# A change to a kernel

A Trainium2 kernel in raw Bass. Each change is traced through the code before it is run; then its result is given, and at the end why.

## The kernel

This version passes the check below. Parts that the changes do not touch are left out, as marked.

~~~python
from contextlib import ExitStack
import concourse.bass as bass
from concourse import mybir
F32 = mybir.dt.float32
F32R = mybir.dt.float32r
BF16 = mybir.dt.bfloat16
I32 = mybir.dt.int32
U8 = mybir.dt.uint8
ALU = mybir.AluOpType
ACT = mybir.ActivationFunctionType
AX = mybir.AxisListType
P = 128
NB = 8
D = 512
DC = D // P
# ... lines 16 to 18 left out
class Shared:
    pass
def symbolic(b):
# ... lines 22 to 38 stand in the diff
    Q, KB, VE = s.Q, s.KB, s.VE
    sem = s.sem
    q_packed = sem(name + "_q_packed")
    kb_ready = sem(name + "_kb_ready")
    s_ready = sem(name + "_s_ready")
    s_taken = sem(name + "_s_taken")
    max_split = sem(name + "_max_split")
    max_turned = sem(name + "_max_turned")
# ... lines 47 to 52 stand in the diff
    hi_done = sem(name + "_hi_done")
    def s_tile(j):
        return j * PER // 4, j * PER % 4
# ... lines 56 to 66 left out
    def dve_max(dve, b, p, j):
# ... lines 68 to 74 left out
        if j == J - 1:
# ... lines 76 to 81 left out
            nc.vector.tensor_tensor(s.m8[:, :, :, 1, 0:HL], s.mx[:, :, :, 0:HL], s.m8[:, :, :, 0, 0:HL],
                                    ALU.subtract).then_inc(max_split, 1)
    def pe_max_turn(pe, b):
        pe.wait_ge(max_split, b + 1)
        if symbolic(b) or b:
            pe.wait_ge(s.v_done, b + 2 if symbolic(b) else min(b + 2, NB))
# ... lines 88 to 107 left out
    def act_exp(act, b, h, g):
        j = 4 * h + g
        act.wait_ge(t_ready, b * J + j + 1)
        if h >= 2 and g == 0:
            act.wait_ge(pv_done, b * HL + h - 1)
        nc.scalar.activation(s.PT[:, j % 8, :], s.ps[:, 2 + j % 2, :], ACT.Exp, scale=scale).then_inc(exp_done, 1)
    def pe_values(pe, b, p, h):
        pe.wait_ge(exp_done, b * J + 4 * h + 4)
        if h == 0:
            pe.wait_ge(msg_done, b)
# ... lines 118 to 132 stand in the diff
    s.J = J
    with nc.Block() as block:
        @block.sync
        def _(sp):
            load(sp, 0, 0)
# ... lines 138 to 147 stand in the diff
            def slot(b, p):
                if has_after(b, 2):
# ... lines 150 to 155 stand in the diff
            s.front.pool_rstd(pool, NB - 2, 0)
            s.front.pool_rstd(pool, NB - 1, 1)
        @block.tensor
        def _(pe):
            prep.pe_queries(pe, 0, 0)
            prep.pe_keys(pe, 0, 0)
# ... lines 162 to 185 left out
        def _(act):
# ... lines 187 to 191 left out
            def slot(b, p):
                for h in range(HL):
                    for g in range(4):
                        act_exp(act, b, h, g)
                        if h == HL // 2 - 1 and g == 1 and has_after(b, 2):
                            prep.act_context(act, b + 2, p)
                            prep.act_queries(act, b + 2, p)
# ... lines 199 to 204 stand in the diff
            prep.dve_queries(dve, 0, 0)
            prep.dve_keys(dve, 0, 0)
            for j in range(J):
                dve_max(dve, 0, 0, j)
            prep.dve_queries(dve, 1, 1)
            prep.dve_keys(dve, 1, 1)
# ... lines 211 to 223 left out
def linked(engine, semaphore):
    count = [0]
    def link(instruction):
        count[0] += 1
        instruction.then_inc(semaphore, 1)
        engine.wait_ge(semaphore, count[0])
    return link
def setup(nc, s, t):
    x_in = [s.sem(f"x_in{b}") for b in range(NB)]
    w_in = s.sem("l0_w_in")
    fold_ready, fold_taken = s.sem("l0_fold_ready"), s.sem("l0_fold_taken")
    chain, stats, moments, rstd, bn_chain, bn_rstd, eps_added = (s.sem(n) for n in ("setup_chain", "ln0_stats", "ln0_moments", "ln0_rstd", "bn_chain", "bn_rstd", "eps_added"))
# ... lines 236 to 240 left out
    with nc.Block() as block:
        @block.sync
        def _(sp):
            for b in range(NB):
                sp.dma_start(s.X[:, b, :], t["x"][b]).then_inc(x_in[b], 16)
        @block.scalar
        def _(act):
            for to, of in loads:
                act.dma_start(to, of).then_inc(w_in, 16)
        @block.gpsimd
        def _(pool):
            nc.gpsimd.memset(s.ones[:, :], 1.0).then_inc(s.ones_ready, 1)
            nc.gpsimd.memset(s.eps[:, :], LN_EPS).then_inc(s.ones_ready, 1)
            nc.gpsimd.memset(s.minus_half[:, :], -0.5).then_inc(s.ones_ready, 1)
            nc.gpsimd.memset(s.VE[:, :, :, :, :], 0.0).then_inc(s.ones_ready, 1)
            pool.wait_ge(w_in, 16 * len(loads))
# ... lines 257 to 260 left out
            pool.wait_ge(moments, NB)
            nc.gpsimd.tensor_scalar(s.var_eps[:, :], s.mv[:, :, 1], LN_EPS, None, ALU.add).then_inc(eps_added, 1)
# ... lines 263 to 265 left out
        def _(pe):
            pe.wait_ge(w_in, 16 * len(loads))
            pe.wait_ge(s.ones_ready, CONSTANTS)
            for c in range(DC):
                nc.tensor.matmul(s.ps[:, 0, 0:1], s.proj[:, c, :], s.ones[:, 0:1], start=(c == 0), stop=(c == DC - 1))
            for c in range(DC):
                nc.tensor.matmul(s.ps[:, 1, 0:P], s.ones[:, :], s.proj[:, c, :], start=(c == 0), stop=(c == DC - 1))
            nc.tensor.matmul(s.ps[:, 2, 0:256], s.wm0, s.w1m0, start=True, stop=True)
            for h in range(2):
                last = nc.tensor.matmul(s.ps[:, 3, h:h + 1], s.w1m0[:, h * P:(h + 1) * P], s.cols0[:, 6:7], start=(h == 0), stop=(h == 1), skip_group_check=True)
            last.then_inc(fold_ready, 1)
# ... lines 277 to 282 stand in the diff
                nc.vector.tensor_copy(s.KB[96:128, p, :, :], s.neg[96:128, :, :]).then_inc(fold_taken, 1)
            dve.wait_ge(fold_ready, 1)
            nc.vector.tensor_copy(s.colsum[:, :], s.ps[:, 0, 0:1]).then_inc(fold_taken, 1)
# ... lines 286 to 288 left out
            dve.wait_ge(bn_rstd, 1)
            link(nc.vector.tensor_tensor(s.bn[:, 2:4], s.bn[:, 0:2], c[:, 8:10], ALU.mult))
            link(nc.vector.tensor_tensor(s.bn[:, 4:6], c[:, 16:18], s.ps[:, 3, 0:2], ALU.add))
# ... lines 292 to 304 stand in the diff
def linear_attention_of_channels(nc, s, t):
    sem = s.sem
    ct_in, c_ready, c_taken = (sem("l0_ct_in0"), sem("l0_ct_in1")), sem("l0_c_ready"), sem("l0_c_taken")
# ... lines 308 to 310 left out
    h_ready, relu_done, o_ready, res_done = sem("l0_h_ready"), sem("l0_relu_done"), sem("l0_o_ready"), sem("l0_res_done")
    A, B = s.A, s.B
    ps = s.ps
    fe = s.front
    def load(sp, b, p):
# ... lines 316 to 318 left out
    class prep:
# ... lines 320 to 340 left out
        def act_context(act, b, p):
# ... lines 342 to 344 left out
            nc.scalar.activation(s.C[:, :], ps[:, B, 0:P], ACT.Copy).then_inc(c_taken, 1)
# ... lines 346 to 352 left out
        def dve_queries(dve, b, p):
            dve.wait_ge(qhi_done, b + 1)
            nc.vector.scalar_tensor_tensor(s.QL[:, :], ps[:, A, :], s.cols0[:, 0:1], s.QH[:, :].bitcast(F32), ALU.add, ALU.subtract).then_inc(qlo_done, 1)
        @staticmethod
        def dve_keys(dve, b, p):
# ... lines 358 to 367 left out
            nc.vector.tensor_tensor(s.KH[32:64, :, :], s.KF[32:64, :, :], s.KH[32:64, :, :], ALU.subtract).then_inc(kx_done, 1)
            dve.wait_ge(v_ready, b + 1)
            nc.vector.scalar_tensor_tensor(s.VS[:, :], s.bk0_row, s.colsum[:, 0:1], ps[:, A, 0:P], ALU.mult, ALU.add).then_inc(v_done, 1)
        @staticmethod
        def pool(pool, b, p):
            spread(nc, s, pool, b, p, 4, s.mask4, kx_done, v_done)
        @staticmethod
        def sp(sp, b, p):
            pack_queries(nc, s, sp, b, p, qlo_done)
    class tail:
# ... lines 378 to 386 left out
        def pe(pe, b, p):
# ... lines 388 to 393 left out
            last.then_inc(o_ready, 1)
        @staticmethod
        def act(act, b, p):
            act.wait_ge(o_ready, b)
            for h in range(2):
                act.wait_ge(h_ready, 2 * b + h + 1)
                nc.scalar.activation(s.H[:, h, :], ps[:, 2 + h, :], ACT.Relu, bias=s.bn[:, 10 + h:11 + h], scale=s.bn[:, 2 + h:3 + h]).then_inc(relu_done, 1)
        @staticmethod
        def dve(dve, b, p):
            dve.wait_ge(o_ready, b + 1)
            fe.before_write(dve, b, res_done)
# ... lines 405 to 411 stand in the diff
    if has_before(b, 2):
        pool.wait_ge(s.t_ready, (b - 1) * s.J)
    for g in range(4):
        if g == 3:
            pool.wait_ge(v_done, b + 1)
            if has_before(b, 2):
                pool.wait_ge(s.pv_done, (b - 1) * HL)
# ... lines 419 to 422 left out
        last = nc.gpsimd.tensor_copy(s.VE[:, p, :, h, h * W:(h + 1) * W], s.VS[:, :].rearrange("p (g h d) -> p g h d", g=4, h=HL)[:, :, h, :])
    last.then_inc(s.kb_ready, 1)
def pack_queries(nc, s, sp, b, p, qlo_done):
# ... lines 426 to 429 left out
    for g in range(4):
        for quadrant, part in enumerate((s.QH, s.QH, s.QL)):
            sp.dma_start(s.Q[32 * quadrant:32 * quadrant + 32, p, g, :].bitcast(F32),
                         part[32 * g:32 * g + 32, :].bitcast(F32)).then_inc(s.q_packed, 16)
class Front:
    def __init__(self, nc, s):
        self.nc, self.s, self.base, self.mbase = nc, s, 0, 0
        sem = s.sem
        self.stats, self.moments, self.eps_added, self.rstd = (sem("fe_" + n) for n in ("stats", "moments", "eps_added", "rstd"))
        self.xn_ready = sem("fe_xn_ready")
        self.turned = sem("fe_turned")
        self.ready = sem("fe_xnT_ready")
    def before_write(self, dve, b, written):
        n = self.mbase + b
        if has_before(b, 1):
            dve.wait_ge(written, b)
            dve.wait_ge(self.stats, n - 1)
        if has_before(b, 2) or self.mbase:
            dve.wait_ge(self.rstd, n - 2)
    def after_write(self, b, p):
        if has_before(b, 1):
            self.dve_stats(b - 1, 1 - p)
        if has_before(b, 2):
            self.dve_moments(p)
    def dve_stats(self, b, p):
        self.nc.vector.bn_stats(self.s.mstats[:, p, :], self.s.X[:, b, :]).then_inc(self.stats, 1)
    def dve_moments(self, p):
        self.nc.vector.bn_aggr(self.s.mmv[:, p, :], self.s.mstats[:, p, :]).then_inc(self.moments, 1)
    def dve_last_moments(self, dve, written):
# ... lines 459 to 462 left out
        dve.wait_ge(self.stats, n - 1)
        self.dve_moments(0)
        dve.wait_ge(self.stats, n)
        self.dve_moments(1)
    def late_waits(self, dve, b, written):
        if has_before(b, 2):
            dve.wait_ge(written, b - 1)
            dve.wait_ge(self.moments, self.mbase + b - 3)
# ... lines 471 to 473 left out
    def late_before_write(self, dve, b):
        if has_before(b, 2):
            dve.wait_ge(self.stats, self.mbase + b - 1)
# ... lines 477 to 486 left out
    def dve_all_moments(self, dve, written):
        for b in range(NB):
            dve.wait_ge(written, b + 1)
            if b >= 2:
                dve.wait_ge(self.moments, self.mbase + b - 1)
            self.dve_stats(b, b % 2)
            dve.wait_ge(self.stats, self.mbase + b + 1)
# ... lines 494 to 496 left out
    def pool_rstd(self, pool, b, p):
        s, n, g = self.s, self.mbase + b, self.nc.gpsimd
        pool.wait_ge(self.moments, n + 1)
        g.tensor_tensor(s.var_eps[:, p:p + 1], s.mmv[:, p, 1:2], s.eps[:, 0:1], ALU.add).then_inc(self.eps_added, 1)
        g.tensor_copy(s.mean[:, b, :], s.mmv[:, p, 0:1])
        pool.wait_ge(self.eps_added, n + 1)
        g.tensor_tensor(s.rstd[:, b, :], s.var_eps[:, p:p + 1], s.minus_half[:, 0:1], ALU.pow).then_inc(self.rstd, 1)
    def dve_normalise(self, dve, b, p):
        s, n = self.s, self.base + b
        if has_before(b, 2):
            dve.wait_ge(self.turned, n - 1)
        self.nc.vector.tensor_scalar(s.xn[:, p, :], s.X[:, b, :], s.mean[:, b, :], s.rstd[:, b, :], ALU.subtract, ALU.mult
                                     ).then_inc(self.xn_ready, 1)
    def pe_turn(self, pe, b, p, bank=0):
        s, n = self.s, self.base + b
        pe.wait_ge(self.xn_ready, n + 1)
        pe.wait_ge(self.ready, n)
# ... lines 514 to 641 stand in the diff
    sem = s.sem
    w_in, mt_ready, mt_taken, g_ready, g_taken, v_ready, v_taken, step = (sem("fa_" + n) for n in (
        "w_in", "mt_ready", "mt_taken", "g_ready", "g_taken", "v_ready", "v_taken", "step"))
# ... lines 645 to 647 left out
    with nc.Block() as block:
        @block.sync
        def _(sp):
            for to, of in loads:
                sp.dma_start(to, of).then_inc(w_in, 16)
        @block.tensor
        def _(pe):
            pe.wait_ge(w_in, 16 * len(loads))
# ... lines 656 to 667 left out
            nc.tensor.matmul(s.ps[:, 7, 8:9], s.ones[:, :], s.bqk[:, 0:1], start=True, stop=True).then_inc(v_ready, 1)
            pe.wait_ge(mt_taken, DC)
            for n in range(2 * DC):
# ... lines 671 to 675 left out
                last.then_inc(g_ready, 1)
            pe.wait_ge(v_taken, 4)
            for h in range(2):
# ... lines 679 to 681 left out
                last.then_inc(g_ready, 1)
        @block.scalar
        def _(act):
            for y in range(DC):
                act.wait_ge(mt_ready, y + 1)
                nc.scalar.activation(MT[:, y, :], s.ps[:, y, :], ACT.Copy).then_inc(mt_taken, 1)
        @block.vector
        def _(dve):
            dve.wait_ge(w_in, 16 * len(loads))
            nc.vector.tensor_tensor(s.bqk[:, 4:8], s.cols1[:, 0:4], s.cols1[:, 4:8], ALU.mult).then_inc(step, 1)
            dve.wait_ge(step, 1)
            nc.vector.tensor_reduce(s.bqk[:, 0:1], s.bqk[:, 4:8], AX.X, ALU.add).then_inc(v_taken, 1)
# ... lines 694 to 701 left out
            for n in range(2 * DC):
                x, h = divmod(n, 2)
                dve.wait_ge(g_ready, n + 1)
# ... lines 705 to 708 left out
def context_attention(nc, s, name, KT, R, scale):
    sem = s.sem
    fe = s.front
    s_ready, r_added, max_done, neg_done, e_done, et_ready, et_taken, den_done, o_ready, res_done = (sem(name + n) for n in (
        "_s_ready", "_r_added", "_max", "_neg", "_e", "_et_ready", "_et_taken", "_den", "_o_ready", "_res"))
    SC, OUT, ET = (1, 2), (4, 5), 3
    with nc.Block() as block:
        @block.gpsimd
        def _(pool):
            slots(pool, lambda b, p: fe.pool_rstd(pool, b, p))
# ... lines 719 to 748 left out
        def _(act):
# ... lines 750 to 754 left out
            def take(b, p):
                act.wait_ge(fe.turned, fe.base + b + 1)
                if has_before(b, 2):
                    act.wait_ge(s_ready, b - 1)
                nc.scalar.activation(s.xnT[:, p, :, :].rearrange("p c t -> p (c t)"), s.ps[:, 0, :], ACT.Copy).then_inc(fe.ready, 1)
# ... lines 760 to 818 left out
def dense(nc, s, name, W, AG, bias, out=None):
    sem = s.sem
    fe = s.front
    y_ready, ag_ready, ag_taken, bias_done, res_done = (sem(name + n) for n in ("_y", "_ag", "_ag_taken", "_bias", "_res"))
    with nc.Block() as block:
        if out is not None:
            @block.sync
            def _(sp):
                with sp.Fori(0, NB) as b:
                    sp.wait_ge(res_done, b + 1)
                    sp.dma_start(out[b], s.X[:, b, :]).then_inc(s.x_out, 16)
                sp.wait_ge(s.x_out, 16 * NB)
        @block.gpsimd
        def _(pool):
            def slot(b, p):
                pool.wait_ge(fe.xn_ready, fe.base + b + 1)
                nc.gpsimd.tensor_tensor(s.X[:, b, :], s.X[:, b, :], bias, ALU.add).then_inc(bias_done, 1)
            if bias is not None:
                slots(pool, slot)
# ... lines 838 to 858 left out
        def _(act):
            def take(b, p):
                act.wait_ge(fe.turned, fe.base + b + 1)
                if has_before(b, 2):
                    act.wait_ge(y_ready, b - 1)
                nc.scalar.activation(s.xnT[:, p, :, :].rearrange("p c t -> p (c t)"), s.ps[:, 0, :], ACT.Copy).then_inc(fe.ready, 1)
            def slot(b, p):
                if AG is not None:
                    act.wait_ge(ag_ready, b + 1)
                    nc.scalar.activation(s.AGS[:, b, :], s.ps[:, 3 + p, 0:160], ACT.Copy).then_inc(ag_taken, 1)
                if has_after(b, 2):
                    take(b + 2, p)
# ... lines 871 to 886 left out
def expert_gates(nc, s, t):
    E, GH, R = 8, 32, 16
    CAPACITY = int(3.0 * NB * P / E)
    step, var_ready, rstd_ready, gap_ready, exp_ready, mine_ready, all_ready = (s.sem("eg_" + n) for n in (
# ... lines 891 to 895 left out
    first = row[:, 360:368].unsqueeze(1).broadcast_to([P, NB, E])
# ... lines 897 to 941 left out
        def _(pool):
            pool.wait_ge(var_ready, 1)
            nc.gpsimd.tensor_tensor(sm[:, 4, :], sm[:, 3, :], s.minus_half[:, :], ALU.pow).then_inc(rstd_ready, 1)
        @block.scalar
        def _(act):
            act.wait_ge(gap_ready, 1)
            nc.scalar.activation(sm[:, 9, :], sm[:, 8, :], ACT.Exp).then_inc(exp_ready, 1)
        @block.tensor
        def _(pe):
            pe.wait_ge(gap_ready, 1)
            nc.tensor.matmul(s.ps[:, 7, 0:16], s.ones[:, :], s.gcount[:, :, :].rearrange("p k e -> p (k e)"), start=True, stop=True).then_inc(all_ready, 1)
    fe = s.front
    tw_ready, tw_turned, tw_taken, y_ready, res_done = (s.sem("ex_" + n) for n in ("tw", "turned", "taken", "y", "res"))
    with nc.Block() as block:
# ... lines 956 to 974 left out
        def _(pool):
            slots(pool, lambda b, p: fe.pool_rstd(pool, b, p))
        @block.tensor
        def _(pe):
            def turn(b, p):
                pe.wait_ge(tw_ready, b + 1)
                if has_before(b, 2):
                    pe.wait_ge(tw_taken, b - 1)
                nc.tensor.transpose(s.ps[:, p, 0:P], s.tw[:, p, :], s.ident).then_inc(tw_turned, 1)
# ... lines 984 to 994 left out
            def slot(b, p):
                act.wait_ge(tw_turned, b + 1)
                if has_before(b, 2):
                    act.wait_ge(y_ready, b - 1)
                nc.scalar.activation(s.twT[:, p, :], s.ps[:, p, 0:P], ACT.Copy).then_inc(tw_taken, 1)
            slots(act, slot)
    fe.mbase += NB
def grouped_query_attention(nc, s, t):
    sem = s.sem
    ct_in, w_in = (sem("l2_ct_in0"), sem("l2_ct_in1")), sem("l2_w_in")
    xn_ready, xt_ready, xt_taken, q_ready, qhi_done, qlo_done, kr_ready, khi_done, kx_done, v_ready, v_done = (sem("l2_" + n) for n in (
        "xn", "xt_ready", "xt_taken", "q_ready", "qhi", "qlo", "kr_ready", "khi", "kx", "v_ready", "v_done"))
    o_ready, res_done = sem("l2_o_ready"), sem("l2_res")
    cleared = sem("l2_cleared")
    A, B, ps, fe = s.A, s.B, s.ps, s.front
# ... lines 1010 to 1012 left out
        def _(sp):
            for to, of in loads:
                sp.dma_start(to, of).then_inc(w_in, 16)
        @block.gpsimd
        def _(pool):
            nc.gpsimd.memset(s.VE[:, :, :, :, :], 0.0).then_inc(cleared, 1)
        @block.vector
        def _(dve):
            nc.vector.memset(s.Q[96:128, :, :, :].bitcast(F32), 0.0).then_inc(cleared, 1)
            dve.wait_ge(w_in, 16 * len(loads))
            for p in range(2):
                nc.vector.tensor_copy(s.KB[96:128, p, :, :], s.neg[96:128, :, :]).then_inc(cleared, 1)
    def load(sp, b, p):
# ... lines 1026 to 1088 left out
        def pool(pool, b, p):
            spread(nc, s, pool, b, p, 2, s.mask2, kx_done, v_done)
        @staticmethod
        def sp(sp, b, p):
            pack_queries(nc, s, sp, b, p, qlo_done)
# ... lines 1094 to 1108 left out
        def act(act, b, p):
            pass
# ... lines 1111 to 1118 left out
def routed_ffn(nc, s, t):
    E, R = 16, 8
    sem = s.sem
    fe = s.front
    step, log_done = sem("rf_step"), sem("rf_log")
    w_in = sem("rf_w_in")
    (y_open, y_ready, zl_ready, l_done, max_done, neg_done, exp_done, c_done, sum_done, inv_done, alpha_done, zw_done, z_turned, z_taken,
     bias_done, res_done) = (sem("rf_" + n) for n in ("y_open", "y", "zl", "l", "max", "neg", "exp", "c", "sum", "inv", "alpha", "zw", "turned", "taken", "bias", "res"))
# ... lines 1127 to 1131 left out
        def _(sp):
            for to, of in loads:
                sp.dma_start(to, of).then_inc(w_in, 16)
        @block.scalar
        def _(act):
            act.wait_ge(step, 1)
            nc.scalar.activation(s.ladj[:, 1, :], s.ladj[:, 0, :], ACT.Ln).then_inc(log_done, 1)
# ... lines 1139 to 1151 left out
    with nc.Block() as block:
        @block.gpsimd
        def _(pool):
            def slot(b, p):
                pool.wait_ge(fe.xn_ready, fe.base + b + 1)
                nc.gpsimd.tensor_tensor(s.X[:, b, :], s.X[:, b, :], s.rows2[:, 0:512], ALU.add).then_inc(bias_done, 1)
                if has_before(b, 2):
                    fe.pool_rstd(pool, b - 2, p)
# ... lines 1160 to 1163 left out
        def _(pe):
            def turn(b, p):
                pe.wait_ge(zw_done, b + 1)
                pe.wait_ge(z_taken, b)
                nc.tensor.transpose(s.ps[:, 5, 0:P], s.zw[:, p, :], s.ident).then_inc(z_turned, 1)
# ... lines 1169 to 1195 left out
        def _(act):
            def take(b, p):
                act.wait_ge(fe.turned, fe.base + b + 1)
                if has_before(b, 2):
                    act.wait_ge(y_open, b - 1)
                nc.scalar.activation(s.xnT[:, p, :, :].rearrange("p c t -> p (c t)"), s.ps[:, 0, :], ACT.Copy).then_inc(fe.ready, 1)
# ... lines 1202 to 1267 left out
def dequantise(nc, s, t):
    LANES = 0x11111111
    w_in, step, bit_step, code_done, hot_done, added, turned, taken = (s.sem("dq_" + n) for n in ("w_in", "step", "bit", "code", "hot", "added", "turned", "taken"))
    with nc.Block() as block:
        @block.sync
        def _(sp):
            sp.dma_start(s.qw[:, :, :], t["qw"]).then_inc(w_in, 16)
            sp.dma_start(s.lut[:, :, :], t["lut4"].rearrange("(c p) v -> p c v", p=P)).then_inc(w_in, 16)
        @block.vector
        def _(dve):
# ... lines 1278 to 1289 left out
            for o in range(DC):
                for k in range(16):
                    if n >= 2:
                        dve.wait_ge(added, n - 1)
                    v.tensor_scalar(s.hot[:, n % 2, :], s.codef[:, o, :], float(k), s.lut[:, o, k:k + 1], ALU.is_equal, ALU.mult).then_inc(hot_done, 1)
# ... lines 1295 to 1308 left out
        def _(pe):
            for o in range(DC):
# ... lines 1311 to 1315 left out
                last.then_inc(turned, 1)
        @block.scalar
        def _(act):
            for o in range(DC):
                act.wait_ge(turned, o + 1)
                nc.scalar.activation(s.WL[:, :, o * P:(o + 1) * P], s.ps[:, o % 2, :].rearrange("p (c o) -> p c o", c=DC), ACT.Copy).then_inc(taken, 1)
def build(nc, t, out, stop=99):
    s = Shared()
    with ExitStack() as top:
        def sb_in(stack):
            return lambda name, shape, dt=F32: stack.enter_context(nc.sbuf_tensor(name, shape, dt))
        sb = sb_in(top)
        s.retired, s.current = [], []
        def sem(name):
            handle = nc.alloc_semaphore(name=name)
            s.current.append(handle)
            return handle
        s.sem = sem
        s.X = sb("X", [P, NB, D])
        s.ident = sb("ident", [P, P])[:]
        s.ident_bf = sb("ident_bf", [P, P], BF16)
        s.ones = sb("ones", [P, P])
        s.ones_blk = {4: sb("ones4", [P, 4, 32])[:], 2: sb("ones2", [P, 2, 32])[:]}
# ... lines 1339 to 1344 left out
        s.stats = sb("stats", [P, NB, 6])
        s.mv = sb("mv", [P, NB, 2])
        s.rstd = sb("rstd", [P, NB, 1])
        s.xn = sb("xn", [P, 2, D])
# ... lines 1349 to 1354 stand in the diff
            s.Q = sb("Q" + tag, [P, 2, 4, 512], F32R)
            s.KB = sb("KB" + tag, [P, 2, 4, HL * P], F32R)
            s.VE = sb("VE" + tag, [P, 2, 4, HL, 32])
# ... lines 1358 to 1366 left out
        with ExitStack() as phase:
# ... lines 1368 to 1375 left out
            s.cols0 = sb("cols0", [P, 18])[:]
            s.bk0_row = sb("bk0_row", [P, P])[:]
# ... lines 1378 to 1383 stand in the diff
        s.retired, s.current = s.current, []
# ... lines 1385 to 1403 stand in the diff
        s.E, s.EWT, s.SR = sb("E", [P, 2, P]), sb("EWT", [P, 2, P]), sb("SR", [P, 2, P])
        s.smax, s.negm, s.den, s.rd = (sb(n, [P, 2]) for n in ("smax", "negm", "den", "rd"))
        if stop >= 2:
            with ExitStack() as phase:
                sb = sb_in(phase)
                s.wq1, s.wk1, s.mt1 = (sb(n, [P, DC, D]) for n in ("wq1", "wk1", "mt1"))
# ... lines 1410 to 1413 left out
        def load_all(loads):
            with nc.Block() as block:
# ... lines 1416 to 1418 left out
                def _(sp):
                    for to, of in loads:
                        sp.dma_start(to, of).then_inc(done, 16)
                    sp.wait_ge(done, 16 * len(loads))
# ... lines 1423 to 1463 left out
        with nc.Block() as block:
            @block.sync
            def _(sp):
                sp.dma_start(out.rearrange("b p d -> p b d"), s.X[:, :, :]).then_inc(s.x_out, 16)
                sp.wait_ge(s.x_out, 16)
def lay_out(inputs):
    import numpy as np
    a = {k: np.asarray(v) for k, v in inputs.items()}
    cont = np.ascontiguousarray
    m = {}
    m["x"] = a["x"]
    m["ctxT"] = cont(a["ctx_4096"].transpose(0, 2, 1))
    m["ident"] = np.eye(P, dtype=np.float32)
    chan = np.array([d * 16 + 4 * g + h for g in range(4) for h in range(4) for d in range(8)])
    m["wq0"] = cont(a["L0_xattn_to_q_w"].T[:, chan])
    m["wk0"] = cont(a["L0_xattn_to_k_w"].T[:, chan])
# ... lines 1480 to 1487 stand in the diff
    m["ctx"] = cont(a["ctx_4096"].transpose(1, 0, 2))
    by_chunk = lambda w: cont(w.reshape(DC, P, -1).transpose(1, 0, 2))
    m["w1f"] = by_chunk(a["L1_ffn_weight"].T)
    m["ag1"] = by_chunk(np.concatenate([a["L1_ffn_lora_A"].transpose(1, 0, 2).reshape(D, P), a["L1_ffn_gw1"].T], axis=1))
    m["lB1"] = a["L1_ffn_lora_B"].reshape(P, D)
    m["rows1"] = np.concatenate([a["L1_ffn_gb1"], a["L1_ffn_ln_gamma"], a["L1_ffn_ln_beta"], a["L1_ffn_gw2"].reshape(-1),
# ... lines 1494 to 1512 left out
    m["cols0"] = cont(np.concatenate([
        a["L0_xattn_to_q_b"][chan][:, None], np.tile(bk.reshape(4, 32).T, (4, 1)), np.zeros((P, 1), np.float32),
# ... lines 1515 to 1517 left out
    for HL in (4, 2):
# ... lines 1519 to 1522 left out
        m[f"ones{HL}"] = cont(np.tile(eye[:, head][None], (P, 1, 1)))
# ... lines 1524 to 1540 left out
~~~

## The check

Each version is built for the chip and then run in the instruction-level simulator with its race detector on. The run must end, and the outputs must be finite and agree with the reference within bounds. A version can fail by a data race, a semaphore race, a deadlock, NaN or inf, wrong values, a read of memory that it has not written, or a refusal by the build. The simulator fills memory that was never written with NaN and refuses most reads of bytes that still belong to an earlier tile.

## Change 1, to the kernel above

~~~diff
--- before.py
+++ after.py
@@ -22,17 +22,22 @@
     return not isinstance(b, int)
 def has_before(b, n):
     return symbolic(b) or b >= n
-def has_after(b, n):
-    return symbolic(b) or b + n < NB
-def slots(engine, slot):
+def has_after(b, n, of=NB):
+    return symbolic(b) or b + n < of
+def slots(engine, slot, n=NB):
     slot(0, 0)
     slot(1, 1)
-    with engine.Fori(1, NB // 2 - 1) as i:
+    with engine.Fori(1, n // 2 - 1) as i:
         for p in range(2):
             slot(2 * i + p, p)
-    slot(NB - 2, 0)
-    slot(NB - 1, 1)
-def packed_attention(nc, s, name, HL, scale, load, prep, tail):
+    slot(n - 2, 0)
+    slot(n - 1, 1)
+class NoSide:
+    @staticmethod
+    def sp(sp, b, p):
+        pass
+    pool = act = sp
+def packed_attention(nc, s, name, HL, scale, load, prep, tail, side=NoSide):
     J = 4 * HL
     W = P * HL
     PER = 512 // W
@@ -47,6 +52,7 @@
     max_rows = sem(name + "_max_rows")
     t_ready = sem(name + "_t_ready")
     exp_done = sem(name + "_exp_done")
+    den_done = sem(name + "_den_done")
     pv_done = sem(name + "_pv_done")
     rden_done = sem(name + "_rden_done")
     msg_done = sem(name + "_msg_done")
@@ -118,15 +124,17 @@
             pe.wait_ge(tail.written, b)
         for g in range(4):
             w = s.PT[:, (4 * h + g) % 8, :]
-            nc.tensor.matmul(s.ps[32 * g:32 * g + 32, 4, :], VE[:, p, g, h, :], w, start=(h == 0), stop=(h == HL - 1))
+            last = nc.tensor.matmul(s.ps[32 * g:32 * g + 32, 5, :], s.ones_blk[HL][:, h, :], w, start=(h == 0), stop=(h == HL - 1))
+        last.then_inc(den_done, 1)
         for g in range(4):
             w = s.PT[:, (4 * h + g) % 8, :]
-            last = nc.tensor.matmul(s.ps[32 * g:32 * g + 32, 5, :], s.ones_blk[HL][:, h, :], w, start=(h == 0), stop=(h == HL - 1))
+            last = nc.tensor.matmul(s.ps[32 * g:32 * g + 32, 4, :], VE[:, p, g, h, :], w, start=(h == 0), stop=(h == HL - 1))
         last.then_inc(pv_done, 1)
     def dve_normalise(dve, b):
-        dve.wait_ge(pv_done, (b + 1) * HL)
+        dve.wait_ge(den_done, (b + 1) * HL)
         nc.vector.reciprocal(s.rden[:, :], s.ps[:, 5, :]).then_inc(rden_done, 1)
         dve.wait_ge(rden_done, b + 1)
+        dve.wait_ge(pv_done, (b + 1) * HL)
         tail.wait_msg_free(dve, b)
         nc.vector.tensor_tensor(s.msg[:, :], s.ps[:, 4, :], s.rden[:, :], ALU.mult).then_inc(msg_done, 1)
     s.q_packed, s.kb_ready, s.msg_done, s.max_rows, s.pv_done, s.t_ready, s.hi_done = q_packed, kb_ready, msg_done, max_rows, pv_done, t_ready, hi_done
@@ -138,10 +146,13 @@
             load(sp, 1, 1)
             prep.sp(sp, 0, 0)
             prep.sp(sp, 1, 1)
+            side.sp(sp, 0, 0)
             def slot(b, p):
                 if has_after(b, 2):
                     load(sp, b + 2, p)
                     prep.sp(sp, b + 2, p)
+                if has_after(b, 1):
+                    side.sp(sp, b + 1, 1 - p)
             slots(sp, slot)
         @block.gpsimd
         def _(pool):
@@ -150,6 +161,7 @@
                     prep.pool(pool, b + 2, p)
                 if has_before(b, 2):
                     s.front.pool_rstd(pool, b - 2, p)
+                side.pool(pool, b, p)
             prep.pool(pool, 0, 0)
             prep.pool(pool, 1, 1)
             slots(pool, slot)
@@ -199,6 +211,7 @@
                 if has_after(b, 1):
                     act_max_rows(act, b + 1, 1 - p)
                 tail.act(act, b, p)
+                side.act(act, b, p)
             slots(act, slot)
         @block.vector
         def _(dve):
@@ -277,6 +290,12 @@
         @block.vector
         def _(dve):
             link = linked(dve, bn_chain)
+            for b in range(NB):
+                dve.wait_ge(x_in[b], 16)
+                nc.vector.bn_stats(s.stats[:, b, :], s.X[:, b, :]).then_inc(stats, 1)
+            for b in range(NB):
+                dve.wait_ge(stats, b + 1)
+                nc.vector.bn_aggr(s.mv[:, b, :], s.stats[:, b, :]).then_inc(moments, 1)
             dve.wait_ge(w_in, 16 * len(loads))
             nc.vector.tensor_copy(s.ident_bf[:, :], s.ident).then_inc(fold_taken, 1)
             for p in range(2):
@@ -292,13 +311,6 @@
             link(nc.vector.tensor_tensor(s.bn[:, 6:8], s.bn[:, 4:6], c[:, 12:14], ALU.subtract))
             link(nc.vector.tensor_tensor(s.bn[:, 8:10], s.bn[:, 6:8], s.bn[:, 2:4], ALU.mult))
             link(nc.vector.tensor_tensor(s.bn[:, 10:12], s.bn[:, 8:10], c[:, 10:12], ALU.add))
-            for b in range(NB):
-                dve.wait_ge(x_in[b], 16)
-            for b in range(NB):
-                nc.vector.bn_stats(s.stats[:, b, :], s.X[:, b, :]).then_inc(stats, 1)
-            for b in range(NB):
-                dve.wait_ge(stats, b + 1)
-                nc.vector.bn_aggr(s.mv[:, b, :], s.stats[:, b, :]).then_inc(moments, 1)
             dve.wait_ge(rstd, 1)
             with dve.Fori(0, NB) as b:
                 nc.vector.tensor_scalar(s.XN[:, b, :], s.X[:, b, :], s.mv[:, b, 0:1], s.rstd[:, b, :], ALU.subtract, ALU.mult).then_inc(chain, 1)
@@ -405,7 +417,34 @@
             nc.vector.scalar_tensor_tensor(s.X[:, b, :], ps[:, 5, :], s.cols0[:, 7:8], s.X[:, b, :], ALU.add, ALU.add).then_inc(res_done, 1)
             fe.after_write(b, p)
     s.v_done = v_done
-    packed_attention(nc, s, "l0", 4, 8 ** -0.5, load, prep, tail)
+    packed_attention(nc, s, "l0", 4, 8 ** -0.5, load, prep, tail, distances(nc, s, t))
+PAIRS = 7
+def distances(nc, s, t):
+    w_in = [s.sem(f"bw_in{p}") for p in range(2)]
+    diff_done, abs_done = s.sem("bw_diff"), s.sem("bw_abs")
+    class side:
+        @staticmethod
+        def sp(sp, b, p):
+            if not has_after(b, 1):
+                return
+            if has_before(b, 2):
+                sp.wait_ge(abs_done, 3 * (b - 1))
+            sp.dma_start(s.SW[:, p, :, :, :], t["w"][b]).then_inc(w_in[p], 16)
+            sp.dma_start(s.SB[:, p, :, :, :], t["base"][b]).then_inc(w_in[p], 16)
+        @staticmethod
+        def pool(pool, b, p):
+            if has_after(b, 1):
+                pool.wait_ge(w_in[p], 16 * (b - p) + 32)
+                nc.gpsimd.tensor_tensor(s.SW[:, p, :, :, :], s.SW[:, p, :, :, :], s.SB[:, p, :, :, :], ALU.subtract).then_inc(diff_done, 1)
+        @staticmethod
+        def act(act, b, p):
+            if has_after(b, 1):
+                act.wait_ge(diff_done, b + 1)
+                for m in range(3):
+                    if m or not isinstance(b, int) or b:
+                        act.wait_ge(abs_done, 3 * b + m)
+                    nc.scalar.activation(s.wscr[:, :, :], s.SW[:, p, :, m, :], ACT.Abs, accum_out=s.wabs[:, b, m:m + 1]).then_inc(abs_done, 1)
+    return side
 def spread(nc, s, pool, b, p, HL, mask, kx_done, v_done):
     W = 32 // HL
     pool.wait_ge(kx_done, b + 1)
@@ -514,128 +553,174 @@
         for c in range(DC):
             last = self.nc.tensor.transpose(s.ps[:, bank, c * P:(c + 1) * P], s.xn[:, p, c * P:(c + 1) * P], s.ident)
         last.then_inc(self.turned, 1)
-def binary_weights(nc, s, t):
-    N = 7168
-    PART = 1792
-    K = N // PART
+def binary_gated_ffn(nc, s, t):
     sem = s.sem
-    base_in = [sem(f"bw_base_in{m}") for m in range(3)]
-    w_in = [sem(f"bw_w_in{q}") for q in range(2)]
-    diff_done, sign_done, sums_done, total_done, coeff_done = (sem("bw_" + n) for n in ("diff", "sign", "sums", "total", "coeff"))
+    fe = s.front
+    I = 2 * PAIRS
+    names = ("g_ready", "u_ready", "silu_done", "h_done", "o_ready", "out_ready", "res_done", "xlo_done", "sums_done", "total_done",
+             "coeff_done", "diff_done", "sign_done", "wp_done", "whi_done", "wlo_done", "hhi_done", "hlo_done")
+    (g_ready, u_ready, silu_done, h_done, o_ready, out_ready, res_done, xlo_done, sums_done, total_done,
+     coeff_done, diff_done, sign_done, wp_done, whi_done, wlo_done, hhi_done, hlo_done) = (sem("ff_" + n) for n in names)
+    w_in = [sem(f"ff_w_in{p}") for p in range(2)]
+    ps = s.ps
+    def part(tile, first, p):
+        return tile[:, p, 0:2, :] if first == 0 else tile[:, p, 0, :]
+    def step(first, j):
+        return j if first == 0 else I + j
+    def sp_load(sp, first, i, p):
+        for to, of in ((s.RW, t["w"]), (s.RB, t["base"])):
+            sp.dma_start(part(to, first, p), of[i][:, p, 0:2, :] if first == 0 else of[i][:, p, 2, :]).then_inc(w_in[p], 16)
+    def pool_diff(pool, first, j, p):
+        pool.wait_ge(w_in[p], 16 * (step(first, j) - p) + 32)
+        nc.gpsimd.tensor_tensor(part(s.RW, first, p), part(s.RW, first, p), part(s.RB, first, p), ALU.subtract).then_inc(diff_done, 1)
+    def act_weights(act, first, j, p):
+        n = step(first, j)
+        act.wait_ge(diff_done, n + 1)
+        nc.scalar.activation(part(s.SG, first, p), part(s.RW, first, p), ACT.Sign).then_inc(sign_done, 1)
+        act.wait_ge(wp_done, n + 1)
+        if first and has_before(j, 2):
+            act.wait_ge(o_ready, j - 1)
+        elif first or has_before(j, 2):
+            act.wait_ge(u_ready, n - 1)
+        nc.scalar.activation(part(s.WH, first, p), part(s.RB, first, p), ACT.Copy).then_inc(whi_done, 1)
+    def dve_weights(dve, first, j, p):
+        n = step(first, j)
+        dve.wait_ge(sign_done, n + 1)
+        for m in range(2 if first == 0 else 1):
+            last = nc.vector.scalar_tensor_tensor(s.RB[:, p, m, :], s.SG[:, p, m, :], s.coeff[:, first + m:first + m + 1], s.RB[:, p, m, :], ALU.mult, ALU.add)
+        last.then_inc(wp_done, 1)
+        dve.wait_ge(whi_done, n + 1)
+        nc.vector.tensor_tensor(part(s.WLO, first, p), part(s.RB, first, p), part(s.WH, first, p).bitcast(F32), ALU.subtract).then_inc(wlo_done, 1)
+    def pe_gate_up(pe, j, p):
+        pe.wait_ge(wlo_done, j + 1)
+        if has_before(j, 2):
+            pe.wait_ge(h_done, j - 1)
+        for m, ready in enumerate((g_ready, u_ready)):
+            for c in range(DC):
+                for k, (w, x) in enumerate(((s.WH, s.XH), (s.WH, s.XLO), (s.WLO, s.XH))):
+                    for h in range(2):
+                        last = nc.tensor.matmul(ps[:, 4 * p + 2 * m + h, :], w[:, p, m, c * P:(c + 1) * P],
+                                                x[:, c, 4 * h:4 * h + 4, :].rearrange("p b t -> p (b t)"),
+                                                start=(c == 0 and k == 0), stop=(c == DC - 1 and k == 2))
+            last.then_inc(ready, 1)
+    def act_silu(act, j, p):
+        act.wait_ge(g_ready, j + 1)
+        nc.scalar.activation(s.SL[:, p, :, :], ps[:, 4 * p:4 * p + 2, :], ACT.Silu).then_inc(silu_done, 1)
+    def dve_hidden(dve, j, p):
+        dve.wait_ge(silu_done, j + 1)
+        dve.wait_ge(u_ready, j + 1)
+        nc.vector.tensor_tensor(s.HF[:, j, :, :], ps[:, 4 * p + 2:4 * p + 4, :], s.SL[:, p, :, :], ALU.mult).then_inc(h_done, 1)
+    def act_split_hidden(act, j, p):
+        act.wait_ge(h_done, j + 1)
+        if has_before(j, 2):
+            act.wait_ge(o_ready, j - 1)
+        nc.scalar.activation(s.HH[:, p, :, :], s.HF[:, j, :, :], ACT.Copy).then_inc(hhi_done, 1)
+    def dve_split_hidden(dve, j, p):
+        dve.wait_ge(hhi_done, j + 1)
+        nc.vector.tensor_tensor(s.HLO[:, p, :, :], s.HF[:, j, :, :], s.HH[:, p, :, :].bitcast(F32), ALU.subtract).then_inc(hlo_done, 1)
+    def pe_down(pe, j, p):
+        pe.wait_ge(wlo_done, I + j + 1)
+        pe.wait_ge(hlo_done, j + 1)
+        if not has_before(j, 1):
+            pe.wait_ge(h_done, I)
+        for q in range(NB):
+            tokens = lambda tile: tile[:, p, :, :].rearrange("p h t -> p (h t)")[:, q * P:(q + 1) * P]
+            for k, (h, w) in enumerate(((s.HH, s.WH), (s.HH, s.WLO), (s.HLO, s.WH))):
+                last = nc.tensor.matmul(ps[:, q, :], tokens(h), w[:, p, 0, :], start=(not has_before(j, 1) and k == 0), stop=(not has_after(j, 1, I) and k == 2))
+            if not has_after(j, 1, I):
+                last.then_inc(out_ready, 1)
+        if has_after(j, 1, I):
+            last.then_inc(o_ready, 1)
     with nc.Block() as block:
         @block.gpsimd
         def _(pool):
+            def diff(first):
+                return lambda j, p: pool_diff(pool, first, j, p)
+            for first in (0, 2):
+                slots(pool, diff(first), I)
             for handle in s.retired:
                 pool.sem_clear(handle)
+            slots(pool, lambda b, p: fe.pool_rstd(pool, b, p))
         @block.sync
         def _(sp):
-            for m in range(3):
-                sp.dma_start(s.WF[:, m, :], t["base"][m]).then_inc(base_in[m], 16)
-                for k in range(K):
-                    j = K * m + k
-                    if j >= 2:
-                        sp.wait_ge(sign_done, 2 * (j - 1))
-                    sp.dma_start(s.WS[:, j % 2, :], t["w"][m][:, k * PART:(k + 1) * PART]).then_inc(w_in[j % 2], 16)
+            for first in (0, 2):
+                for p in range(2):
+                    if first:
+                        sp.wait_ge(wlo_done, I + p - 1)
+                    sp_load(sp, first, 0, p)
+                with sp.Fori(1, PAIRS) as i:
+                    for p in range(2):
+                        sp.wait_ge(wlo_done, step(first, 2 * i + p) - 1)
+                        sp_load(sp, first, i, p)
+        @block.tensor
+        def _(pe):
+            def turn(b, p):
+                pe.wait_ge(fe.xn_ready, fe.base + b + 1)
+                if has_before(b, 2):
+                    pe.wait_ge(xlo_done, b - 1)
+                for c in range(DC):
+                    last = nc.tensor.transpose(ps[:, p, c * P:(c + 1) * P], s.xn[:, p, c * P:(c + 1) * P], s.ident)
+                last.then_inc(fe.turned, 1)
+            slots(pe, turn)
+            pe.wait_ge(sums_done, 1)
+            nc.tensor.matmul(ps[:, 7, 0:3], s.ones[:, :], s.wsum[:, 0:3], start=True, stop=True).then_inc(total_done, 1)
+            pe.wait_ge(xlo_done, NB)
+            slots(pe, lambda j, p: pe_gate_up(pe, j, p), I)
+            slots(pe, lambda j, p: pe_down(pe, j, p), I)
+        @block.scalar
+        def _(act):
+            def take(b, p):
+                act.wait_ge(fe.turned, fe.base + b + 1)
+                nc.scalar.activation(s.XH[:, :, b, :], ps[:, p, :].rearrange("p (c t) -> p c t", c=DC), ACT.Copy).then_inc(fe.ready, 1)
+            slots(act, take)
+            act_weights(act, 0, 0, 0)
+            def gate(j, p):
+                if has_after(j, 1, I):
+                    act_weights(act, 0, j + 1, 1 - p)
+                else:
+                    act_weights(act, 2, 0, 0)
+                act_silu(act, j, p)
+            slots(act, gate, I)
+            act_split_hidden(act, 0, 0)
+            def down(j, p):
+                if has_after(j, 1, I):
+                    act_weights(act, 2, j + 1, 1 - p)
+                    act_split_hidden(act, j + 1, 1 - p)
+            slots(act, down, I)
         @block.vector
         def _(dve):
-            for j in range(3 * K):
-                m, k = divmod(j, K)
-                dve.wait_ge(base_in[m], 16)
-                dve.wait_ge(w_in[j % 2], 16 * (j // 2 + 1))
-                nc.vector.tensor_tensor(s.WS[:, j % 2, :], s.WS[:, j % 2, :], s.WF[:, m, k * PART:(k + 1) * PART], ALU.subtract).then_inc(diff_done, 1)
-            dve.wait_ge(sign_done, 6 * K)
-            nc.vector.tensor_reduce(s.wsum[:, 0:3], s.wabs[:, :].rearrange("p (m k) -> p m k", m=3), AX.X, ALU.add).then_inc(sums_done, 1)
+            nc.vector.tensor_reduce(s.wsum[:, 0:3], s.wabs[:, :, :].rearrange("p k m -> p m k"), AX.X, ALU.add).then_inc(sums_done, 1)
+            def split(b, p):
+                dve.wait_ge(fe.ready, fe.base + b + 1)
+                nc.vector.tensor_tensor(s.XLO[:, :, b, :], ps[:, p, :].rearrange("p (c t) -> p c t", c=DC), s.XH[:, :, b, :].bitcast(F32), ALU.subtract).then_inc(xlo_done, 1)
+                if has_after(b, 2):
+                    fe.dve_normalise(dve, b + 2, p)
+            for b in range(2):
+                fe.dve_normalise(dve, b, b)
+            slots(dve, split)
             dve.wait_ge(total_done, 1)
-            nc.vector.tensor_scalar(s.coeff[:, 0:3], s.ps[:, 0, 0:3], 1.0 / (N * P), None, ALU.mult).then_inc(coeff_done, 1)
+            nc.vector.tensor_scalar(s.coeff[:, 0:3], ps[:, 7, 0:3], 1.0 / (I * P * D), None, ALU.mult).then_inc(coeff_done, 1)
             dve.wait_ge(coeff_done, 1)
-            for m in range(3):
-                nc.vector.scalar_tensor_tensor(s.WF[:, m, :], s.SG[:, m, :], s.coeff[:, m:m + 1], s.WF[:, m, :], ALU.mult, ALU.add).then_inc(coeff_done, 1)
-        @block.scalar
-        def _(act):
-            for j in range(3 * K):
-                m, k = divmod(j, K)
-                act.wait_ge(diff_done, j + 1)
-                nc.scalar.activation(s.SG[:, m, k * PART:(k + 1) * PART], s.WS[:, j % 2, :], ACT.Sign).then_inc(sign_done, 1)
-                if j:
-                    act.wait_ge(sign_done, 2 * j)
-                nc.scalar.activation(s.wscr[:, :], s.WS[:, j % 2, :], ACT.Abs, accum_out=s.wabs[:, j:j + 1]).then_inc(sign_done, 1)
-        @block.tensor
-        def _(pe):
-            pe.wait_ge(sums_done, 1)
-            nc.tensor.matmul(s.ps[:, 0, 0:3], s.ones[:, :], s.wsum[:, 0:3], start=True, stop=True).then_inc(total_done, 1)
-def gated_ffn(nc, s, t):
-    sem = s.sem
-    fe = s.front
-    I = 14
-    g_ready, u_ready, silu_done, h_done, o_ready, res_done = (sem("ff_" + n) for n in ("gate", "up", "silu", "hidden", "out", "res"))
-    xt_taken = sem("ff_xt_taken")
-    W1 = s.WF[:, 0, :].rearrange("p (c i) -> p c i", c=DC)
-    W3 = s.WF[:, 1, :].rearrange("p (c i) -> p c i", c=DC)
-    W2 = s.WF[:, 2, :].rearrange("p (c d) -> p c d", c=I)
-    with nc.Block() as block:
-        @block.vector
-        def _(dve):
-            slots(dve, lambda b, p: fe.dve_normalise(dve, b, p))
-        @block.tensor
-        def _(pe):
-            slots(pe, lambda b, p: fe.pe_turn(pe, b, p))
-        @block.scalar
-        def _(act):
-            def slot(b, p):
-                act.wait_ge(fe.turned, fe.base + b + 1)
-                nc.scalar.activation(s.XNT[:, :, b, :], s.ps[:, 0, :].rearrange("p (c t) -> p c t", c=DC), ACT.Copy).then_inc(fe.ready, 1)
-            slots(act, slot)
-    with nc.Block() as block:
-        @block.tensor
-        def _(pe):
-            def gate_up(h, j):
-                n = h * I + j
-                rhs = lambda c: s.XNT[:, c, :, :].rearrange("p (h b) t -> p h (b t)", h=2)[:, h, :]
-                if j >= 2:
-                    pe.wait_ge(silu_done, n - 1)
-                for c in range(DC):
-                    last = nc.tensor.matmul(s.ps[:, j % 2, :], W1[:, c, j * P:(j + 1) * P], rhs(c), start=(c == 0), stop=(c == DC - 1))
-                last.then_inc(g_ready, 1)
-                if j >= 2:
-                    pe.wait_ge(h_done, n - 1)
-                for c in range(DC):
-                    last = nc.tensor.matmul(s.ps[:, 2 + j % 2, :], W3[:, c, j * P:(j + 1) * P], rhs(c), start=(c == 0), stop=(c == DC - 1))
-                last.then_inc(u_ready, 1)
-            def down(h, j):
-                pe.wait_ge(h_done, h * I + j + 1)
-                for q in range(4):
-                    last = nc.tensor.matmul(s.ps[:, 4 + q, :], s.HT[:, j % 2, q * P:(q + 1) * P], W2[:, j, :], start=(j == 0), stop=(j == I - 1))
-                last.then_inc(o_ready, 1)
-            with pe.Fori(0, 2) as h:
-                gate_up(h, 0)
-                for j in range(1, I):
-                    gate_up(h, j)
-                    down(h, j - 1)
-                down(h, I - 1)
-        @block.scalar
-        def _(act):
-            with act.Fori(0, 2) as h:
-                for j in range(I):
-                    act.wait_ge(g_ready, h * I + j + 1)
-                    if j >= 2:
-                        act.wait_ge(h_done, h * I + j - 1)
-                    nc.scalar.activation(s.SL[:, j % 2, :], s.ps[:, j % 2, :], ACT.Silu).then_inc(silu_done, 1)
-        @block.vector
-        def _(dve):
-            with dve.Fori(0, 2) as h:
-                for j in range(I):
-                    dve.wait_ge(silu_done, h * I + j + 1)
-                    dve.wait_ge(u_ready, h * I + j + 1)
-                    if j >= 2:
-                        dve.wait_ge(o_ready, h * I + j - 1)
-                    nc.vector.tensor_tensor(s.HT[:, j % 2, :], s.ps[:, 2 + j % 2, :], s.SL[:, j % 2, :], ALU.mult).then_inc(h_done, 1)
-                dve.wait_ge(o_ready, h * I + I)
-                for q in range(4):
-                    nc.vector.tensor_tensor(s.X[:, 4 * h + q, :], s.X[:, 4 * h + q, :], s.ps[:, 4 + q, :], ALU.add).then_inc(res_done, 1)
-            fe.dve_all_moments(dve, res_done)
-        @block.gpsimd
-        def _(pool):
-            slots(pool, lambda b, p: fe.pool_rstd(pool, b, p))
+            dve_weights(dve, 0, 0, 0)
+            def gate(j, p):
+                if has_after(j, 1, I):
+                    dve_weights(dve, 0, j + 1, 1 - p)
+                else:
+                    dve_weights(dve, 2, 0, 0)
+                dve_hidden(dve, j, p)
+            slots(dve, gate, I)
+            dve_split_hidden(dve, 0, 0)
+            def down(j, p):
+                if has_after(j, 1, I):
+                    dve_weights(dve, 2, j + 1, 1 - p)
+                    dve_split_hidden(dve, j + 1, 1 - p)
+            slots(dve, down, I)
+            for b in range(NB):
+                dve.wait_ge(out_ready, b + 1)
+                fe.before_write(dve, b, res_done)
+                nc.vector.tensor_tensor(s.X[:, b, :], ps[:, b, :], s.X[:, b, :], ALU.add).then_inc(res_done, 1)
+                fe.after_write(b, b % 2)
+            fe.dve_last_moments(dve, res_done)
     fe.base += NB
     fe.mbase += NB
 def fold_text_attention(nc, s, t):
@@ -1349,6 +1434,7 @@
         s.xnT = sb("xnT", [P, 2, DC, P])
         s.ps = top.enter_context(nc.psum_tensor("ps", [P, 8, 512], F32))
         s.A, s.B = 6, 7
+        s.wabs = sb("wabs", [P, PAIRS, 3])
         s.x_out = s.sem("x_out")
         s.front = Front(nc, s)
         def packed_buffers(sb, tag, HL):
@@ -1378,6 +1464,7 @@
             s.colsum, s.colsum_row = sb("colsum", [P, 1]), sb("colsum_row", [P, P])
             s.weff, s.bn = sb("weff", [P, 256]), sb("bn", [P, 14])
             s.C, s.H = sb("C", [P, P]), sb("H", [P, 2, 512])
+            s.SW, s.SB, s.wscr = sb("SW", [P, 2, 2, 3, D]), sb("SB", [P, 2, 2, 3, D]), sb("wscr", [P, 2, D], BF16)
             s.current = []
             setup(nc, s, t)
             linear_attention_of_channels(nc, s, t)
@@ -1385,19 +1472,15 @@
         if stop >= 1:
             with ExitStack() as phase:
                 sb = sb_in(phase)
-                s.WF = sb("WF", [P, 3, 7168])
-                with ExitStack() as prep:
-                    sb = sb_in(prep)
-                    s.SG = sb("SG", [P, 3, 7168], BF16)
-                    s.WS, s.wscr = sb("WS", [P, 2, 1792]), sb("wscr", [P, 1792], BF16)
-                    s.wabs, s.wsum, s.coeff = sb("wabs", [P, 12]), sb("wsum", [P, 3]), sb("coeff", [P, 3])
-                    binary_weights(nc, s, t)
-                for handle in s.retired:
-                    nc.release_semaphore(handle)
-                sb = sb_in(phase)
-                s.XNT = sb("XNT", [P, DC, NB, P])
-                s.SL, s.HT = sb("SL", [P, 2, 512]), sb("HT", [P, 2, 512])
-                gated_ffn(nc, s, t)
+                s.XH, s.XLO = (sb(n, [P, DC, NB, P], F32R) for n in ("XH", "XLO"))
+                s.RW, s.RB, s.SG = sb("RW", [P, 2, 2, D]), sb("RB", [P, 2, 2, D]), sb("SG", [P, 2, 2, D], BF16)
+                s.WH, s.WLO = (sb(n, [P, 2, 2, D], F32R) for n in ("WH", "WLO"))
+                s.HF, s.SL = sb("HF", [P, 2 * PAIRS, 2, 512]), sb("SL", [P, 2, 2, 512])
+                s.HH, s.HLO = (sb(n, [P, 2, 2, 512], F32R) for n in ("HH", "HLO"))
+                s.wsum, s.coeff = sb("wsum", [P, 3]), sb("coeff", [P, 3])
+                binary_gated_ffn(nc, s, t)
+            for handle in s.retired:
+                nc.release_semaphore(handle)
         sb = sb_in(top)
         s.ctx = sb("ctx", [P, NB, D])
         s.ctxT = sb("ctxT", [P, DC, NB, P])
@@ -1480,8 +1563,11 @@
     m["wk0_rep"] = cont(np.tile(m["wk0"].reshape(P, 4, 1, 32), (1, 1, 3, 1)).reshape(P, 4, 96))
     m["proj_k"] = a["L0_xattn_proj_k"]
     m["wm0"] = cont(a["L0_xattn_merge_w"][:, chan])
-    m["base"] = np.stack([cont(a[f"L0_ffn_mean_w{n}"].T.reshape(-1, P, k).transpose(1, 0, 2)).reshape(P, 7168) for n, k in ((1, 1792), (3, 1792), (2, 512))])
-    m["w"] = np.stack([cont(a[f"L0_ffn_w{n}"].T.reshape(-1, P, k).transpose(1, 0, 2)).reshape(P, 7168) for n, k in ((1, 1792), (3, 1792), (2, 512))])
+    def ffn(n1, n3, n2):
+        up = [a[n].reshape(PAIRS, 2, P, DC, P).transpose(0, 4, 1, 3, 2).reshape(PAIRS, P, 2, D) for n in (n1, n3)]
+        return cont(np.stack([*up, a[n2].T.reshape(PAIRS, 2, P, D).transpose(0, 2, 1, 3)], axis=3))
+    m["base"] = ffn(*(f"L0_ffn_mean_w{n}" for n in (1, 3, 2)))
+    m["w"] = ffn(*(f"L0_ffn_w{n}" for n in (1, 3, 2)))
     m["wq1"], m["wk1"] = (cont(a["L1_xattn_" + n].reshape(DC, P, D).transpose(1, 0, 2)) for n in ("Wq", "Wk"))
     m["cols1"] = cont(np.concatenate([a["L1_xattn_" + n].reshape(DC, P).T for n in ("bq", "bk")], axis=1))
     m["ctxT_all"] = cont(a["ctx_4096"].reshape(NB, P, DC, P).transpose(3, 2, 0, 1))
~~~

### Trace

1. The hunks, in order.
 - `slots` and `has_after` gain a count. `NoSide` and a `side` argument are added.
 - `den_done` is a new semaphore in `packed_attention`. In `pe_values` the bank 5 matmuls now precede the bank 4 ones, and `dve_normalise` waits on `den_done`, then `pv_done`.
 - Side calls are added on sync, gpsimd and scalar.
 - In `setup`, the `bn_stats`/`bn_aggr` loops move to the front of the vector block.
 - `distances` streams `t["w"]` and `t["base"]` into `SW`/`SB`, subtracts, and accumulates |diff| into `wabs`.
 - `binary_weights` and `gated_ffn` are replaced by `binary_gated_ffn`.
 - `wabs` joins the top allocations; `SW`, `SB`, `wscr` join phase 0; `XH` to `coeff` join phase 1. The host layout of `w` and `base` changes.

2. `slots` with n=14: slots 0 and 1, then Fori(1, 6) gives j=2..11, then 12 and 13. All 14 are covered, with p = j % 2. `NoSide` sets `pool = act = sp` inside the class body, where `sp` is a staticmethod object, so each call works.

3. `pe_values`: can bank 5 be overwritten while the vector engine still reads it? At h == 0 the PE waits `msg_done >= b`, and `msg_done` follows the reciprocal through `rden_done`. Closed. `den_done` rises once per h, HL per b, so (b+1)*HL matches. The increment sits on the last of four matmuls, and the TensorE page of the Trainium skill says matmuls complete in program order. Within a batch, PT reuse at h >= 2 is guarded by `pv_done`, which comes from the later matmul and therefore covers both readers.

4. The wait on `tail.written` precedes both loops. In l0, `tail.dve` reads bank 5 as its output (`ps[:, 5, :]`), and `res_done` as `tail.written` would guard it; the wait still comes before the first bank 5 write. Could `tail.pe` write bank 5 for b before the reciprocal of b ends? It needs the message, which follows the reciprocal. Closed.

5. `setup`: `stats` and `moments` still count 8 each, and each `bn_stats` waits for its own `x_in[b]`. The old code needed all x before `tensor_scalar`; that read follows `rstd`, which follows `moments >= NB`. Closed.

6. `distances.sp`: b runs 0..7, with b=7 returning by `has_after`. Call order on sync: `side.sp(0,0)`, then slot b calls `side.sp(b+1, 1-p)` if has_after(b,1). Slot 6 calls b=7 and returns. Inside the Fori, i=1..2, b = 2..5 gives weights 3..6. Seven loads, matching PAIRS. In the symbolic case `has_before(b+1, 2)` is true and b >= 3, so the wait `3*(b-1)` is right: pair b-2 has finished its three Abs reads. SB is also released, since the subtraction precedes Abs through `diff_done`.

7. `w_in[p]` values: for b, p: 16*(b-p)+32. b=0: 32; b=2: 64; b=6: 128; b=1, p=1: 32; b=5: 96. Each pair adds 32 on its slot, and pair b+2 is issued only after pair b was consumed, so no increment of pair b+2 can meet the wait of pair b. In `slots`, slot 6 is static with p=0 and runs; slot 7 is skipped. Closed.

8. Does sync block in a cycle? Slot b issues `load(b+2)` and `prep.sp(b+2)`, then waits for `abs_done >= 3*b`, that is, Abs through pair b-1. `side.act(b-1)` ends the scalar's slot b-1. Scalar slot b-1 contains the preparation of b+1, whose loads sync issued in slot b-1. In that slot sync's wait on `abs_done` was only for Abs of b-2. Pool slot b runs `prep.pool(b+2)`, `pool_rstd(b-2)`, then `side.pool(b)`. `prep.pool(b+2)` needs kx/v for b+2, which depend on sync's slot b load and on scalar context work of slot b. Scalar `side.act(b)` is after that work in slot b. Spread waits `t_ready >= (b+1)*J` and `pv_done >= (b+1)*HL` for work of batch b, and these precede the end of scalar slot b as far as the scalar exps go. `pool_rstd(b-2)` needs moments of b-2, written in `tail.dve` of slot b by `after_write`. `tail.dve(b)` needs `o_ready >= b+1`, whose relus are in `tail.act(b)`, before `side.act(b)`. No cycle appears in the printed lines.

9. `wabs` and `wscr`: each Abs after the first waits for all previous Abs, which orders `wscr` writes. At b symbolic m=0 the condition is true. wscr [P,2,D] matches SW[:, p, :, m, :] of [P,2,D]. `accum_out` of s.wabs[:, b, m:m+1] with symbolic b is a dynamic slice as in `s.X[:, b, :]`. The accumulator is fp32, wscr alone bf16. The last Abs is not awaited by semaphore; the Block end closes it, as other blocks rely on.

10. DMA shapes: `t["w"][b]` is [P, 2, 3, D], SW[:, p] the same. The host stack: up is [PAIRS,P,2,D], and w2's `.T` reshape (PAIRS,2,P,D) transposed (0,2,1,3) is [PAIRS,P,2,D]; stacked on axis 3 gives [PAIRS,P,2,3,D]. For up, axes (pair, sub, i, c, d) become (pair, d, sub, c, i): partition d, columns c*P+i. This is the `w[:, p, m, c*P:(c+1)*P]` stationary needed. Hidden chunk j = 2*pair+sub; `of[i][:, p, 0:2, :]` agrees.

11. FFN loads: first=0 loads i=0 for both p without wait, then j=2..13 wait `wlo_done >= j-1`, meaning WLO of j-2 is done; RB's last reader is that subtraction, RW's last is Sign, earlier. For first=2, p=0 waits I-1 = 13 (j=12), p=1 waits 14; in the Fori step = 14+j, minus 1, right. `w_in`: n=14: 16*14+32 = 256, eighth load on slot 0; n=15: 256. Right.

12. `act_weights`, SG reuse: Sign of n writes SG[p] while dve of n-2 reads it? Sign n needs diff n, which needs load n, which needs wlo n-2. Closed. WH reuse: first=0 waits `u_ready >= n-1` (PE pair n-2 done). first=2: j=0 waits u_ready >= 13, j=1 waits >= 14, right; j>=2 waits `o_ready >= j-1`. WLO reuse follows WH through `whi_done`. Closed.

13. Order of scalar against vector: scalar gate(j): weights j+1, silu j. Vector: weights j+1, hidden j. Weights j+1 needs u_ready >= j, i.e. pair j-1 on PE, which needs `h_done >= j-2`, from earlier slots. At j=1 PE pair 1 has no wait. Closed. `SL[p]` reuse at j: silu j writes SL that hidden j-2 reads; g_ready j implies PE passed h_done >= j-1. HF is 14 deep. Silu reads banks 4p,4p+1 while PE writes 4p+2,4p+3: different banks. PE writes for j+2 wait for h_done.

14. Start of gate: banks 0 and 1 were read by the `split` and `take`; `xlo_done >= NB` precedes. Bank 7 total: pair 1 writes bank 7 while `coeff` reads it? wlo_done for pair 0 needs coeff. Closed. In the turn phase, scalar `take` reads bank p, then vector `split` follows `fe.ready`. PE's turn b+2 waits xlo_done. `dve_normalise(b+2)` waits turned >= n-1 and is issued after split b. At step b in vector, ready b+1 needs xn b, done. Closed.

15. Down: vector `down(j)` weights j+1 waits sign; scalar waits `o_ready >= j` for weights j+1, i.e. down j-1, which needs wlo and hlo j-1. `act_split_hidden(0)` needs h_done. Vector's order: weights 2,0 then hidden 13, split 0; scalar: weights 2,0, silu 13, split 0. HLO reuse follows HH's o_ready. `pe_down` start at j=0 static and stop at 13; `o_ready` totals 13; the last awaited is o_ready >= 12. Banks 0..7 all need h_done >= 14 at j=0. Closed. Is start inside slots with symbolic j false? `not has_before` is false, right.

16. Output: `out_ready` per q, residual into X, `before_write`, `after_write`, and last moments. Vector reads bank q while PE writes later banks. `pool_rstd` runs after the diffs. `sem_clear` of retired: those now include the bw semaphores of phase 0, plus `x_out`, appended before `s.retired, s.current = s.current, []` unless `s.current = []` in phase 0 drops it, which it does. `Front` semaphores are likewise dropped. The clear runs in a later block.

17. Space. Phase 1 bytes per partition: XH, XLO 32768; RW, RB 16384; SG 4096; WH, WLO 16384; HF 57344; SL 8192; HH, HLO 16384. Together 151,552, where the old phase held WF 86,016 plus SG 43,008 plus WS 14,336 and wscr 3,584, 146,944. Growth is 4,608 and 84 for wabs. Top totals: X 16384, xn 4096, xnT 4096, constants about 2 KiB, so phase 1 stays well under 208 KiB. Phase 0 gains SW 24576, SB 24576, wscr 2048: 51,200. Packed buffers: Q 16384, KB 16384, VE 4096 at HL=4 (2*4*4*32*4); KB = 2*4*512*4 = 16384; PT, with 8 of 512 in fp32, 16384; XN 16384. With X and the rest, roughly 130 KiB before, though left-out lines hide the exact sum.

18. Are F32R operands legal? XH is written by ACT Copy as F32R and XLO by a vector subtraction into F32R; matmul pairs are F32R both. `w[:, p, m, ...]` stationary and rhs of 512 columns give one bank. `wsum` is 3 fp32 by `ones` fp32. `s.ps[:, 4*p:4*p+2, :]` reads two banks, matching SL[:, p]. The vector multiply has one PSUM input. Silu was used before.

19. Weighed: no certain fault appears. The riskiest new access is the SW/SB ring during attention, closed by `sp.wait_ge(abs_done, 3 * (b - 1))`; the unseen part is phase 0 space. The forecast is a pass.

Verdict before the run: it passes the check (chance of passing: 77 in 100).

### Result

The version passed the check.

## Why change 1 passed

A near version deadlocked:

~~~text
DeadlockException: Deadlock detected!
simulate(): machine quiescent with 10 timeline(s) still parked — deadlock:
  Core 0: PL waits for SP, SP waits for DVE, DVE waits for ACT, ACT waits for PL.
  The program has branches, so an instruction said to be still to come may never run.
  Core 0: PL is stuck at I-2462 (TensorTensor, kernel.py:575): ff_w_in0 (Sem180) is 64 and must be >= 96. SP I-2628 (DMACopy, kernel.py:572) adds 16 on each pass of its loop, and SP is stuck in that loop at I-8707; 5 more instructions would add to it.
[cut]
~~~

From that version to this one:

~~~diff
--- before.py
+++ after.py
@@ -23,6 +23,6 @@
 def has_before(b, n):
     return symbolic(b) or b >= n
-def has_after(b, n):
-    return symbolic(b) or b + n < NB
+def has_after(b, n, of=NB):
+    return symbolic(b) or b + n < of
 def slots(engine, slot, n=NB):
     slot(0, 0)
@@ -627,8 +627,8 @@
             tokens = lambda tile: tile[:, p, :, :].rearrange("p h t -> p (h t)")[:, q * P:(q + 1) * P]
             for k, (h, w) in enumerate(((s.HH, s.WH), (s.HH, s.WLO), (s.HLO, s.WH))):
-                last = nc.tensor.matmul(ps[:, q, :], tokens(h), w[:, p, 0, :], start=(not has_before(j, 1) and k == 0), stop=(not has_after(j, I - NB + 1) and k == 2))
-            if not has_after(j, I - NB + 1):
+                last = nc.tensor.matmul(ps[:, q, :], tokens(h), w[:, p, 0, :], start=(not has_before(j, 1) and k == 0), stop=(not has_after(j, 1, I) and k == 2))
+            if not has_after(j, 1, I):
                 last.then_inc(out_ready, 1)
-        if has_after(j, I - NB + 1):
+        if has_after(j, 1, I):
             last.then_inc(o_ready, 1)
     with nc.Block() as block:
@@ -676,5 +676,5 @@
             act_weights(act, 0, 0, 0)
             def gate(j, p):
-                if has_after(j, I - NB + 1):
+                if has_after(j, 1, I):
                     act_weights(act, 0, j + 1, 1 - p)
                 else:
@@ -684,5 +684,5 @@
             act_split_hidden(act, 0, 0)
             def down(j, p):
-                if has_after(j, I - NB + 1):
+                if has_after(j, 1, I):
                     act_weights(act, 2, j + 1, 1 - p)
                     act_split_hidden(act, j + 1, 1 - p)
@@ -704,5 +704,5 @@
             dve_weights(dve, 0, 0, 0)
             def gate(j, p):
-                if has_after(j, I - NB + 1):
+                if has_after(j, 1, I):
                     dve_weights(dve, 0, j + 1, 1 - p)
                 else:
@@ -712,5 +712,5 @@
             dve_split_hidden(dve, 0, 0)
             def down(j, p):
-                if has_after(j, I - NB + 1):
+                if has_after(j, 1, I):
                     dve_weights(dve, 2, j + 1, 1 - p)
                     dve_split_hidden(dve, j + 1, 1 - p)
~~~

The easiest break is the lookahead in the gate pass. Its 14 slots run statically at 0, 1, 12 and 13, while `has_after` compares static indices with `NB` = 8 unless told otherwise. `has_after(j, 1, I)` compares with 14, so slots 0, 1 and 12 take `act_weights(act, 0, j + 1, 1 - p)` and only slot 13 takes the else branch.

The near version wrote `I - NB + 1` = 7, tested as `b + 7 < 8`. Slot 0 passes, but slot 1 (8 < 8) falls into `act_weights(act, 2, 0, 0)` and `dve_weights(dve, 2, 0, 0)`. That is step 14, whose `diff_done` wait is 15, while step 2 is skipped.

The message fits. `ff_w_in0` is 64 after loads 0 and 2. Pool needs 96 for load 4 (16 * 4 + 32). Sync withholds load 4 until `wlo_done` reaches 3. The third increment belongs to the vector engine's third `dve_weights` call, which here is step 14 instead of step 2 and waits for `sign_done` 15 from the scalar engine. The scalar engine waits for Pool's fifteenth subtraction, closing PL, SP, DVE, ACT. The message names the engines and Pool's wait; the scalar wait at slot 1 follows from the printed code.

The deciding rule comes from the code: each engine must take steps in the order its neighbours count.

The trace in hindsight. Steps 13 and 15 decided it: they followed the scalar, vector and PE order through both passes. Step 13 is false in "At j=1 PE pair 1 has no wait": `pe_gate_up` at j=1 skips only the `h_done` wait and still waits `wlo_done` for 2. Step 13 took "weights j+1" as given and never evaluated `has_after(j, 1, I)` at static slots 0, 1, 12 and 13, where the near version broke. Steps 8 and 17 rested partly on left-out lines; "roughly 130 KiB before" in step 17 is a guess. The pass settles space and the build's acceptance of the operands, and shows no hang in the simulator; it does not settle the chip.

To carry over. When a loop helper gains a trip count, evaluate every guard at each static slot, first two and last two, against that count: a bound for another length can pass at slot 0 and fail at slot 1, while symbolic slots hide it.
